# A change to a kernel

A Trainium2 kernel in raw Bass. Each change is traced through the code before it is run; then its result is given, and at the end why.

## The inputs

From the reference program:

~~~python
kernel_name = 'mk_lm_tower_d1_tok_ids512_r4_3dceb4'
~~~

The reference program's inputs, by name, type and shape:

~~~text
x: int32 [8, 512]
mask_BS_i1_0: int32 [8, 512]
itok_BS_0_999: int32 [8, 512]
itok_BS_0_63: int32 [8, 512]
mask_BS_i0_1: int32 [8, 512]
mask_BS_b0_1: bool [8, 512]
L0_tok_emb: float32 [128, 192]
L0_tok_Wq: float32 [2, 192, 192]
L0_tok_bq: float32 [2, 192]
L0_tok_Wk: float32 [2, 192, 192]
L0_tok_bk: float32 [2, 192]
L0_tok_Wv: float32 [2, 192, 192]
L0_tok_bv: float32 [2, 192]
L0_tok_Wo: float32 [2, 192, 192]
L0_tok_bo: float32 [2, 192]
L0_tok_W1: float32 [2, 768, 192]
L0_tok_b1: float32 [2, 768]
L0_tok_W2: float32 [2, 192, 768]
L0_tok_b2: float32 [2, 192]
L0_tok_g1: float32 [2, 192]
L0_tok_beta1: float32 [2, 192]
L0_tok_g2: float32 [2, 192]
L0_tok_beta2: float32 [2, 192]
L0_tok_gf: float32 [192]
L0_tok_betaf: float32 [192]
L0_tok_Wc: float32 [128, 192]
L0_tok_bc: float32 [128]
L0_attn_ind: float32 [128, 128]
L0_attn_a1_in_w: float32 [384, 128]
L0_attn_a1_in_b: float32 [384]
L0_attn_a1_out_w: float32 [128, 128]
L0_attn_a1_out_b: float32 [128]
L0_attn_a1_ln1_g: float32 [128]
L0_attn_a1_ln1_b: float32 [128]
L0_attn_a1_ln2_g: float32 [128]
L0_attn_a1_ln2_b: float32 [128]
L0_attn_a1_l1_w: float32 [512, 128]
L0_attn_a1_l1_b: float32 [512]
L0_attn_a1_l2_w: float32 [128, 512]
L0_attn_a1_l2_b: float32 [128]
L0_attn_a2_in_w: float32 [384, 128]
L0_attn_a2_in_b: float32 [384]
L0_attn_a2_out_w: float32 [128, 128]
L0_attn_a2_out_b: float32 [128]
L0_attn_a2_ln1_g: float32 [128]
L0_attn_a2_ln1_b: float32 [128]
L0_attn_a2_ln2_g: float32 [128]
L0_attn_a2_ln2_b: float32 [128]
L0_attn_a2_l1_w: float32 [512, 128]
L0_attn_a2_l1_b: float32 [512]
L0_attn_a2_l2_w: float32 [128, 512]
L0_attn_a2_l2_b: float32 [128]
L0_ffn_ln_g: float32 [128]
L0_ffn_ln_b: float32 [128]
L0_ffn_wg_group: float32 [128, 4]
L0_ffn_wg_inner: float32 [4, 128, 8]
L0_ffn_W1: float32 [4, 8, 128, 512]
L0_ffn_b1: float32 [4, 8, 512]
L0_ffn_W2: float32 [4, 8, 512, 128]
L0_ffn_b2: float32 [4, 8, 128]
L0_ffn_gln_g: float32 [4, 128]
L0_ffn_gln_b: float32 [4, 128]
~~~

## The kernel

This version passes the check below. Parts that the changes do not touch are left out, as marked.

~~~python
from collections import namedtuple
from contextlib import ExitStack
import itertools
import numpy as np
import concourse.bass as bass
from concourse import mybir
F32, F32R, BF16 = mybir.dt.float32, mybir.dt.float32r, mybir.dt.bfloat16
I32, U32, U8 = mybir.dt.int32, mybir.dt.uint32, mybir.dt.uint8
ALU, ACT, AX = mybir.AluOpType, mybir.ActivationFunctionType, mybir.AxisListType
P = 128
B, S = 8, 512
NT = S // P
VOCAB = 128
D, H, DH = 192, 12, 16
KT = 2
DP = D // KT
LAYERS, FF = 2, 768
FC = FF // P
E = 128
IH = E // DH
IF = 512 // P
G, X, XH = 4, 8, 512
XC = XH // P
W17 = DH + 1
# ... lines 25 to 28 left out
SLOTS = 4
XE = G * X
# ... lines 31 to 37 left out
class Phase:
# ... lines 39 to 47 left out
    def sem(self, name):
        self.sems.append(self.sem_ctx.enter_context(self.nc.semaphore(f"{self.name}_{name}")))
        return self.sems[-1]
    def leave(self, eng):
        eng.drain().then_inc(self.done, 1)
        eng.wait_ge(self.go, 1)
# ... lines 54 to 59 left out
Shared = namedtuple("Shared", "count tab ident onerow")
Fore = namedtuple("Fore", "steps at tensor sync gpsimd scalar vector")
class Chain:
    def __init__(self, eng, sem):
        self.eng, self.sem, self.n = eng, sem, 0
# ... lines 65 to 68 left out
    def after(self, n=None):
        self.eng.wait_ge(self.sem, self.n if n is None else n)
class Tiles:
    def __init__(self, ph, banks, order, name=""):
        self.banks, self.number = banks, {key: n for n, key in enumerate(order)}
# ... lines 74 to 84 left out
    def take(self, eng, key):
        n = self.number[key]
        eng.wait_ge(self.full[n % self.ring], n // self.ring + 1)
# ... lines 88 to 90 left out
    def wait_copied(self, eng, key):
        n = self.number[key]
        eng.wait_ge(self.free[n % self.ring], n // self.ring + 1)
# ... lines 94 to 100 left out
class Seam:
    def __init__(self, nc, ctx, outer):
        ph = Phase(nc, "seam", ctx, outer)
# ... lines 104 to 112 left out
        qk, qk_f32 = both("qk", 4 * KT * S)
        self.q_st = [ph.sb("q_st0", [P, H // 2, S], F32R), q_st1[:, :].rearrange("p (c q) -> p c q", q=S)]
        self.qk = qk[:, :].rearrange("p (c q) -> p c q", q=S)
        self.h = [rows[:, S * j:S * (j + 1)].rearrange("p (t e) -> p t e", e=E)
                  for rows, slots in ((qk_f32, range(4, 8)), (q_st1_f32, range(4, 6))) for j in slots]
        self.k_st = [ph.sb(f"k_st{j}", [P, H // 2 * (S + 4)], F32R) for j in range(2)]
# ... lines 119 to 127 left out
def embed(nc, a, outer, xs):
    with ExitStack() as ctx:
        ph = Phase(nc, "embed", ctx, outer, again=True)
        N = B * S
        HALF = N // 8
# ... lines 133 to 144 left out
        def _(sp):
            sp.dma_start(emb[:, :], a["emb"]).then_inc(loaded, 16)
            sp.dma_start(vocab[:, :], a["iota"]).then_inc(loaded, 16)
            for c in range(8):
                part = slice(c * HALF, c * HALF + HALF)
                sp.dma_start(ids[:, part], a["ids"][:, part]).then_inc(ids_in[c], 16)
# ... lines 151 to 156 left out
        def _(dve):
            dve.wait_ge(loaded, 32)
            for c in range(8):
                part = slice(c * HALF, c * HALF + HALF)
                dve.wait_ge(ids_in[c], 16)
                dve.tensor_copy(idsf[:, part], ids[:, part]).then_inc(casted, 1)
                dve.wait_ge(casted, c + 1)
                dve.tensor_scalar(onehot[:, part], idsf[:, part], vocab[:, 0:1], None,
# ... lines 165 to 181 left out
        def _(pe):
            for t in range(N // P // 2):
                pe.wait_ge(hot, t // 2 + 1)
                bank = tiles.claim(pe, t)
                for j in range(2):
                    tok = slice((2 * t + j) * P, (2 * t + j + 1) * P)
# ... lines 188 to 200 left out
def tower(nc, a, outer, shared, seam, xs, fore):
    with ExitStack() as ctx:
        ph = Phase(nc, "tower", ctx, outer, again=True)
        ITEMS, PAIRS, QUAD, PT, HALVES, LAG_V = LAYERS * B, NT * H // 2, 4, 6, 6, 4
# ... lines 205 to 221 left out
        qk = seam.qk[0:DP, :, :].rearrange("p (w k) q -> p w k q", k=KT)
        q_st, k_st = seam.q_st, [flat[:, :].rearrange("p (c q) -> p c q", q=S + 4) for flat in seam.k_st]
# ... lines 224 to 245 left out
        A_XT, A_QK, A_QG, A_SG, A_V, A_PGT, A_OG, B_OG1 = 0, (1, 2, 3, 4), 5, 6, (9, 10), 12, 23, 1
        C_OT, C_O, C_STAT, C_X1, C_UP, C_DOWN = 5, (7, 8), 9, 12, range(13, 19), range(19, 23)
        TILE_O, TILE_ROWS = 8, 9
        F_NORM, F_FINISH = 2, 3
        STEPS = range(-PAIRS, ITEMS * PAIRS + PAIRS + 6)
        loads_in = {(k, layer): ph.sem(f"{k}_in{layer}") for k in ("query", "proj", "ffn") for layer in range(LAYERS)}
        ident_in, consts_in = ph.sem("ident_in"), ph.sem("consts_in")
        consts_set, ones_in = ph.sem("consts_set"), ph.sem("ones_in")
        wq_scaled, o_clear = ph.sem("wq_scaled"), ph.sem("o_clear")
# ... lines 255 to 260 stand in the diff
        xb_ready, xb2_ready = ph.sem("xb_ready"), ph.sem("xb2_ready")
        moments, roots, normed = ([ph.sem(f"{n}{ln}") for ln in range(2)] for n in ("moments", "roots", "normed"))
        x_final = ph.sem("x_final")
        dve_chain, pool_chain = ph.sem("dve_chain"), ph.sem("pool_chain")
        block = ctx.enter_context(nc.Block())
        def blocks(i):
            return range(max(i - 1, 0), min(i + 2, NT))
# ... lines 268 to 273 left out
        def pair(g):
            n, p = divmod(g, PAIRS)
            return n, QUERY_TILES[p // (H // 2)], 2 * (p % (H // 2))
        def is_item(n):
            return 0 <= n < ITEMS
        def has_pair(g):
            return 0 <= g < ITEMS * PAIRS
        def by_vector(g, j):
            return g % 2 == 1 and j == 0
        def fore_step(g):
            return fore.steps[g - fore.at] if 0 <= g - fore.at < len(fore.steps) else None
        def tile_of(g, at):
            q, rest = divmod(g - at, H // 2)
# ... lines 287 to 292 stand in the diff
        def _(pe):
            pe.wait_ge(ident_in, 16)
            pe.wait_ge(consts_set, 6)
            pe.wait_ge(o_clear, 1)
            induced = fore.tensor(pe, obank_left=(o_free, NT * ITEMS))
            def turn(key, src, k):
                bank = dense.claim(pe, key)
                for t in range(NT):
                    mm = pe.transpose(bank[0:DP, t * P:t * P + P], src[:, t, k * DP:k * DP + DP], ident[:, :])
                dense.filled(mm, key)
            def by_rows(key, lhs, rhs, tiles_, kts):
                bank = dense.claim(pe, key)
                for j, t in enumerate(tiles_):
# ... lines 306 to 309 left out
            def before(m, p):
# ... lines 311 to 316 left out
                if p in A_QK:
                    w, c = divmod(A_QK.index(p), KT)
# ... lines 319 to 322 left out
                    bank = dense.claim(pe, ("qk", m, w, c))
# ... lines 324 to 326 left out
                    dense.filled(mm, ("qk", m, w, c))
                if p == A_SG:
                    pe.wait_ge(qg_ready, 4 * (m + 1))
# ... lines 330 to 332 left out
                    for c in range(KT):
                        for w, kw in ((0, 2), (1, 2), (0, 3)):
                            pe.matmul(bank[:, :], qg[:, w, c, :], qk[:, kw, c, :], start=(n == 0), stop=False)
# ... lines 336 to 338 left out
                if p in A_V:
                    t = A_V.index(p)
# ... lines 341 to 349 left out
                if p == A_PGT:
# ... lines 351 to 355 left out
                if p == A_OG:
# ... lines 357 to 359 left out
                    for t in range(NT):
                        mm = pe.matmul(bank[0:H, 0:D], pgT[:, t, :], v[j][:, t, :, 0:DH],
                                       start=(t == 0), stop=(t == NT - 1))
                    dense.filled(mm, ("og", m))
            def after(m, p):
# ... lines 365 to 369 left out
                if p in C_O:
                    for k in range(KT):
                        dense.wait_copied(pe, ("oT", m, k))
                    t = C_O.index(p)
# ... lines 374 to 378 left out
                if p in C_UP:
                    c = C_UP.index(p)
# ... lines 381 to 389 left out
                if p in C_DOWN:
                    t = C_DOWN.index(p)
                    if t == 0:
                        for c in range(FC):
                            dense.wait_copied(pe, ("up", m, c))
                    by_rows(("down", m, t), hid, w2, (t,), FC)
            for g in STEPS:
                n, p = divmod(g, PAIRS)
                if has_pair(g):
                    _, i, h0 = pair(g)
                    j = n % 2
# ... lines 401 to 409 stand in the diff
                                       stack(k_st[j], h0 + e)[:, first_key(i):first_key(i) + width(i)],
                                       start=True, stop=True)
                        scores.filled(mm, ("s", g, e))
                gq = g - LAG_V
                if g % 2 == 0 and has_pair(gq):
                    nq, i, h0 = pair(gq)
                    tq = gq // (H // 2)
# ... lines 417 to 423 left out
                    for jb, t in enumerate(bl):
# ... lines 425 to 430 left out
                if is_item(n + 1):
                    before(n + 1, p)
                if is_item(n) and p == B_OG1:
# ... lines 434 to 436 left out
                if is_item(n - 1):
# ... lines 438 to 460 left out
        def _(sp):
            def load_queries(layer):
                for dst, src in ((wqk, "wqk"), (cols, "cols")):
                    sp.dma_start(dst[layer][:], a[src][layer]).then_inc(loads_in["query", layer], 16)
            def load_projections(layer):
                for dst, src in ((wvo, "wvo"), (rows, "rows")):
                    sp.dma_start(dst[layer][:], a[src][layer]).then_inc(loads_in["proj", layer], 16)
            def load_ffn(layer):
                if layer:
                    sp.wait_ge(x_final, layer * B)
                for dst, src in ((w1, "w1"), (w2, "w2"), (b1c, "b1c"), (rows2, "rows2")):
                    sp.dma_start(dst[:], a[src][layer]).then_inc(loads_in["ffn", layer], 16)
            def restack(m):
                j, b = m % 2, m % B
                if m >= 2:
                    scores.take(sp, ("s", PAIRS * (m - 1) - 1, 1))
                for par in range(2):
                    p = 64 * par + 3 * DH
                    sp.dma_start(k_st[j][p:p + 1, :, :].bitcast(F32),
                                 a["kb"][b:b + 1, 0:1, :].broadcast_to([1, H // 2, S + 4])).then_inc(kb_in[j], 16)
                if m == 0:
                    for dst, src in ((headrow, "headrow"), (band, "band")):
                        sp.dma_start(dst[:], a[src]).then_inc(consts_in, 16)
                    load_ffn(0)
                    load_queries(1)
                    load_projections(1)
                for w in range(2):
                    for c in range(KT):
                        dense.wait_copied(sp, ("qk", m, w, c))
                    for part in (2 * w, 2 * w + 1):
# ... lines 491 to 497 stand in the diff
                            src = a["qk"][j, w].rearrange("(c par d) q -> par d c q", par=2, d=DH)
                            p = 64 * par + DH * row
                            sp.dma_start(buf[p:p + DH, :, c0:c0 + S].bitcast(F32), src[par])\
                                .then_inc(stacked[j][par], 16)
            def load_pad(m):
                if m:
# ... lines 504 to 515 left out
            induced = fore.sync(sp, tower_scores=[("s", PAIRS * n - 1, 1) for n in (ITEMS - 1, ITEMS)])
# ... lines 517 to 520 left out
        def _(pool):
# ... lines 522 to 525 left out
            for j in range(2):
                pool.memset(v[j][:, :, :, DH:W17], 1.0).then_inc(consts_set, 1)
# ... lines 528 to 536 left out
            for g in STEPS:
                n, p = divmod(g, PAIRS)
                if is_item(n) and p == 0:
# ... lines 540 to 546 left out
                    pool.tensor_tensor(xb[n % 2][:, :, :], xs[n % B][:, :, :],
                                       rows[layer][:, BO:BO + 1, :].broadcast_to([P, NT, D]), ALU.add)\
                        .then_inc(xb_ready, 1)
                if is_item(n - 2) and p == F_NORM - 1:
                    root(n - 2, 1)
                if is_item(n - 2) and p == F_FINISH:
# ... lines 553 to 555 left out
                    ch.mark(pool.tensor_tensor(x[:, :, :], x[:, :, :],
                                               rows2[:, G2:G2 + 1, :].broadcast_to([P, NT, D]), ALU.mult))
                    ch.after()
                    pool.tensor_tensor(x[:, :, :], x[:, :, :],
                                       rows2[:, BE2:BE2 + 1, :].broadcast_to([P, NT, D]), ALU.add)\
                        .then_inc(x_final, 1)
                if is_item(n + 1) and p == A_QG:
                    m = n + 1
                    for w in range(2):
                        for c in range(KT):
                            dense.wait_copied(pool, ("qk", m, w, c))
                    if m:
                        dense.take(pool, ("sg", m - 1))
                    for w in range(2):
                        for c in range(KT):
                            pool.tensor_scalar(qg[:, w, c, 0:H], heads[:, c, :], qk[:, w, c, 0:1].bitcast(F32),
                                               None, ALU.mult).then_inc(qg_ready, 1)
                if is_item(n - 1) and p == C_STAT + 1:
                    root(n - 1, 0)
                if is_item(n - 1) and p == C_X1:
                    m, layer = n - 1, (n - 1) // B
                    x, base = xs[m % B], xb[m % 2]
                    pool.wait_ge(normed[0], m + 1)
                    for row, op in ((G1, ALU.mult), (BE1, ALU.add), (B2, ALU.add)):
                        ins = pool.tensor_tensor(base[:, :, :], (x if row == G1 else base)[:, :, :],
                                                 rows[layer][:, row:row + 1, :].broadcast_to([P, NT, D]), op)
                        if row == B2:
                            ins.then_inc(xb2_ready, 1)
# ... lines 584 to 600 stand in the diff
                    nq = tq // NT
                    i = QUERY_TILES[tq % NT]
                    gc = 0 if left(i) else len(blocks(i)) * P
                    hs = slice(side * HALVES, side * HALVES + HALVES)
                    pool.wait_ge(expd, HALVES * (u + 1))
                    dense.wait_copied(pool, ("v0", nq))
                    if tq >= 2:
                        pool.wait_ge(o_tok, tokens_out(tq - 2))
                    r0 = HALVES * u % PR
                    pool.tensor_tensor(glob[:, tq % 2, hs, :], v0[:, nq % 2, hs, :],
                                       prob[:, r0:r0 + HALVES, gc:gc + 1].broadcast_to([P, HALVES, W17]), ALU.mult)\
# ... lines 612 to 616 left out
        def _(act):
            act.wait_ge(consts_set, 1)
            for j in range(2):
                for par in range(2):
                    p = 64 * par + 3 * DH
                    act.dma_start(q_st[j][p:p + 1, :, :].bitcast(F32).rearrange("o c (t q) -> o (c t) q", q=P),
                                  onesr[:, None, :].broadcast_to([1, H // 2 * NT, P])).then_inc(ones_in, 16)
            induced = fore.scalar(act, probT_left=(o_full, NT * ITEMS), kq_left=(qk_out, 64 * ITEMS),
                                  xT_left=("v", ITEMS - 1, 1))
            def relu(m, c):
                bank = dense.take(act, ("up", m, c))
                if m and c == 0:
                    dense.take(act, ("down", m - 1, NT - 1))
                dense.copied(act.activation(hid[:, c, :], bank[:, :], ACT.Relu, bias=b1c[:, c:c + 1]),
# ... lines 631 to 636 stand in the diff
                        hg = 2 * g + e
                        scores.wait_copied(act, ("s", g, e))
                        act.activation(prob[:, hg % PR, 0:width(i)], prob[:, hg % PR, 0:width(i)], ACT.Exp,
                                       bias=negmax[:, hg % PR:hg % PR + 1], scale=-1.0).then_inc(expd, 1)
                tq = tile_of(g, TILE_O)
                if tq is not None:
                    if tq >= 2:
# ... lines 644 to 646 left out
                if is_item(n + 1):
# ... lines 648 to 654 left out
                    if p in A_QK:
                        w, c = divmod(A_QK.index(p), KT)
                        bank = dense.take(act, ("qk", m, w, c))
                        act.wait_ge(wq_scaled, layer + 1)
                        if m and p == A_QK[0]:
                            act.wait_ge(qk_out, 64 * m)
                            dense.take(act, ("sg", m - 1))
                        act.activation(qk[:, 2 * w, c, :], bank[0:DP, :], ACT.Identity,
# ... lines 663 to 670 left out
                if is_item(n - 1):
# ... lines 672 to 686 left out
                    if p in C_UP and C_UP.index(p) % 2 == 0:
                        relu(m, C_UP.index(p))
# ... lines 689 to 700 left out
        def _(dve):
# ... lines 702 to 704 left out
            def scale_queries(layer):
                dve.wait_ge(loads_in["query", layer], 32)
                ch.mark(dve.tensor_scalar(cols[layer][:, 0, :], cols[layer][:, 0, :], DH ** -0.5, None, ALU.mult))
                dve.tensor_scalar(wqk[layer][:, 0, :, :], wqk[layer][:, 0, :, :], DH ** -0.5, None, ALU.mult)\
# ... lines 709 to 727 left out
            def gather(tq):
# ... lines 729 to 737 left out
                ch.mark(dve.reciprocal(orec[:, :], osum[:, :, DH]))
# ... lines 739 to 743 left out
                dve.tensor_tensor(x[:, i, :].rearrange("p (h d) -> p h d", d=DH), osum[:, :, 0:DH],
                                  orec[:, :, None].broadcast_to([P, H, DH]), ALU.mult).then_inc(o_tok, 1)
# ... lines 746 to 749 left out
            def before(m, p):
                layer, j = m // B, m % 2
                if p in A_QK:
                    w, c = divmod(A_QK.index(p), KT)
                    bank = dense.take(dve, ("qk", m, w, c))
                    dve.wait_ge(split_hi, m * 4 + w * KT + c + 1)
                    dense.copied(dve.scalar_tensor_tensor(
                        qk[:, 2 * w + 1, c, :], bank[0:DP, :], cols[layer][:, w, c:c + 1],
                        qk[:, 2 * w, c, :].bitcast(F32), ALU.add, ALU.subtract), ("qk", m, w, c))
# ... lines 759 to 766 left out
                if p in A_V:
                    t = A_V.index(p)
# ... lines 769 to 772 left out
                    dense.copied(dve.tensor_tensor(
                        v[j][:, 2 * t:2 * t + 2, :, 0:DH],
                        bank[:, 0:2 * D].rearrange("p (t h d) -> p t h d", t=2, d=DH),
                        rows[layer][:, BV:BV + 1, :].broadcast_to([P, 2, D])
                        .rearrange("p t (h d) -> p t h d", d=DH), ALU.add), ("v", m, t))
# ... lines 778 to 783 left out
                if p == A_PGT:
# ... lines 785 to 794 left out
            def after(m, p):
                layer, x, base = m // B, xs[m % B], xb[m % 2]
                if p in C_O:
                    t = C_O.index(p)
# ... lines 799 to 811 left out
                if p in C_UP and C_UP.index(p) % 2:
                    c = C_UP.index(p)
# ... lines 814 to 818 left out
                if p in C_DOWN:
                    t = C_DOWN.index(p)
# ... lines 821 to 826 left out
            induced = fore.vector(dve, x_final=(x_final, B + 1), xT_left=("v", ITEMS - 1, 1), kq_left=(qk_out, 64 * ITEMS))
            scale_queries(0)
            for g in STEPS:
                n, p = divmod(g, PAIRS)
                if g == PAIRS:
# ... lines 832 to 845 left out
                if is_item(n + 1):
                    before(n + 1, p)
                if is_item(n) and p == B_OG1:
# ... lines 849 to 852 left out
                if is_item(n - 1):
                    after(n - 1, p)
                if is_item(n - 2) and p == 0:
# ... lines 856 to 858 left out
                if is_item(n - 2) and p == F_NORM:
# ... lines 860 to 874 left out
def induce(nc, a, outer, shared, seam, xs):
    with ExitStack() as ctx:
        ph = Phase(nc, "induce", ctx, outer)
        PERIOD, PAIRS, QUAD, PT = 16, IH // 2, 4, 4
        A_STAT, A_NORM, A_X, A_H, A_MOM, A_X3 = -23, -21, -19, -17, -15, -13
        A_U, A_K, A_V, A_STORE, A_STACK = -11, -9, -8, -8, -6
# ... lines 881 to 888 left out
        SCATTER, ADDENDS = range(118, 134), 109
        FORE_END, FORE_AT = 24, LAYERS * B * NT * H // 2 - 17
        FORE = range(A_STAT, FORE_END)
        STEPS = range(FORE_END, (B - 1) * PERIOD + SCATTER[-1] + 1)
# ... lines 893 to 903 left out
        kq = seam.qk[:, 0:4, :]
        k1_st = [st[:, 0:PAIRS, :] for st in seam.q_st]
        q2_st = [flat[:, 0:PAIRS * S].rearrange("p (c q) -> p c q", q=S) for flat in seam.k_st]
        q1_st = [seam.q_st[0][:, PAIRS + j, :].rearrange("p (c q) -> p c q", q=P) for j in range(2)]
        k2_st = [flat[:, PAIRS * S:PAIRS * (S + P)].rearrange("p (c q) -> p c q", q=P) for flat in seam.k_st]
        q1, k2 = (seam.k_st[0][:, PAIRS * (S + P) + 2 * P * j:PAIRS * (S + P) + 2 * P * (j + 1)]
                  .rearrange("p (w q) -> p w q", q=P) for j in range(2))
        low1, low2 = (seam.k_st[1][0:n, PAIRS * (S + P) + 2 * P * j:PAIRS * (S + P) + 2 * P * (j + 1)]
                      .rearrange("p (w q) -> p w q", q=P) for j, n in enumerate((IH, IH * NT)))
        xT = seam.xT
        ident, count, tab = shared.ident, shared.count, shared.tab
# ... lines 915 to 933 left out
        early_in, wout_in, ffn_in, late_in = (ph.sem(n) for n in ("early_in", "wout_in", "ffn_in", "late_in"))
# ... lines 935 to 953 left out
        ROWS = 3 * DH
# ... lines 955 to 959 left out
        def restack(sp, buf, src_of, sem):
            for row in range(3):
                src = src_of(row).rearrange("(c par d) q -> par d c q", par=2, d=DH)
                for par in range(2):
                    p = 64 * par + DH * row
                    sp.dma_start(buf[p:p + DH, :, :].bitcast(F32), src[par]).then_inc(sem, 16)
        def pad_regions(eng, half_):
            for e in range(half_, XE, 2):
                at = eng.value_load(tail[0:1, e:e + 1], min_val=0, max_val=XE * REGION - TB)
                eng.dma_start(a["zs"][bass.ds(at, TB), :], a["padrows"]).then_inc(padded, 16)
# ... lines 970 to 985 left out
        def on_tensor(pe, obank_left=None):
# ... lines 987 to 1066 left out
            def pieces(m, p):
# ... lines 1068 to 1120 left out
                if p == UP1:
                    pe.wait_ge(ffn_in, FFN)
# ... lines 1123 to 1177 left out
                if p == GATE:
                    pe.wait_ge(late_in, LATE)
# ... lines 1180 to 1223 left out
        def on_sync(sp, tower_scores=None):
            def lower(at, m, buf, low):
                dense.wait_copied(sp, (("m1", "m2")[at], m))
                n = low.shape[0] // 2
                for par in range(2):
                    for part in range(2):
                        row = 64 * par + ROWS + part
                        sp.dma_start(buf[row:row + 1, :, :].bitcast(F32), low[par * n:par * n + n, part, :].bitcast(F32))\
                            .then_inc(low_in[at][m % 2], 16)
            def ones(j):
                for par in range(2):
                    for row in range(64 * par + ROWS, 64 * par + ROWS + 2):
                        for buf, n in ((k1_st[j], NT), (k2_st[j], 1)):
                            sp.dma_start(buf[row:row + 1, :, :].bitcast(F32).rearrange("r c (t q) -> r (c t) q", q=P),
                                         onesr[:, None, :].broadcast_to([1, PAIRS * n, P])).then_inc(ones_in[j], 16)
            def step(g):
                if g == A_STAT:
                    for dst, src in ((fcols, "fcols"), (wc, "wc"), (bc, "bc"), (ind, "ind"), (ecols, "ecols"),
                                     (win, "win"), (erows, "erows")):
                        sp.dma_start(dst, a[src]).then_inc(early_in, 16)
# ... lines 1244 to 1252 left out
                for m, p in items(g):
# ... lines 1254 to 1287 left out
                    if p == ADDENDS:
                        sp.wait_ge(x5_ready, m + 1)
                        for j, part in enumerate((h2, x5)):
                            sp.dma_start(a["base"][m, j], part[:, :, :]).then_inc(base_out, 16)
# ... lines 1292 to 1295 left out
        def on_gpsimd(pool, chain=0, v_left=None):
            if chain:
                for j in range(NV2):
                    pool.memset(v2[j][:, :, DH:W17], 1.0).then_inc(consts_set, 1)
# ... lines 1300 to 1318 left out
            def step(g):
                if v_left and g == A_STAT:
                    pool.memset(half, -0.5).then_inc(fore_set, 1)
                for j, at in enumerate((A_STAT, A_STAT + PERIOD)):
                    if v_left and g == at:
                        pool.wait_ge(v_left[0], v_left[1][j])
                        pool.memset(v1[j][:, :, :, DH:W17], 1.0).then_inc(fore_set, 1)
# ... lines 1326 to 1352 left out
                for m, p in items(g):
# ... lines 1354 to 1372 left out
                    if p == Z_ROWS:
                        zm = z[m % 2]
                        if m == 0:
                            pool.wait_ge(late_in, LATE)
# ... lines 1377 to 1381 left out
        def on_scalar(act, probT_left=None, kq_left=None, xT_left=None):
# ... lines 1383 to 1397 left out
            def pieces(m, p):
# ... lines 1399 to 1438 left out
                if p == UP1:
                    bank = dense.take(act, ("up1", m))
                    act.wait_ge(ffn_in, FFN)
# ... lines 1442 to 1482 left out
                if p == Z_T:
                    act.wait_ge(late_in, LATE)
# ... lines 1485 to 1525 left out
        def on_vector(dve, chain=0, x_final=None, xT_left=None, kq_left=None):
# ... lines 1527 to 1539 left out
            def normalise(k, m, dst, src, sem, n=NT, again=0):
# ... lines 1541 to 1562 left out
            def peaks(m, p):
                if p in S1:
                    if m and p == S1[0]:
                        dense.take(dve, ("m1", m - 1))
                    for head in (2 * S1.index(p), 2 * S1.index(p) + 1):
# ... lines 1568 to 1570 left out
                if p in S2:
                    if m and p == S2[0]:
                        dense.take(dve, ("m2", m - 1))
                    for head in (2 * S2.index(p), 2 * S2.index(p) + 1):
# ... lines 1575 to 1578 left out
            def row(j):
                return gs[:, j, :]
            def spread(j):
                return gs[:, j, :, None].broadcast_to([P, N5, X])
            def first(src, n, hot):
                done(dve.tensor_reduce(row(n), src, AX.X, ALU.max))
                done(dve.tensor_tensor(hot, src, spread(n), ALU.is_equal))
                done(dve.tensor_tensor(hot, hot, rank[:, None, :].broadcast_to([P, N5, X]), ALU.mult))
                done(dve.tensor_reduce(row(5), hot, AX.X, ALU.max))
# ... lines 1588 to 1595 left out
            def coefficients(m):
                dve.wait_ge(gexp_out, m + 1)
                done(dve.tensor_scalar(row(4), row(3), 1.0, None, ALU.add))
                done(dve.reciprocal(row(4), row(4)))
                done(dve.tensor_tensor(row(3), row(3), row(4), ALU.mult))
                if m:
                    dve.wait_ge(coef_out, 16 * m)
                for j, hot in enumerate((ga, gb)):
                    for k in range(2):
                        dve.tensor_tensor(parts[:, :, 2 * j + k, :], outer_(hot), weights(4 - k)[:, :, 0:G], ALU.mult)
                    ins = dve.tensor_tensor(coef[:, :, j * G:j * G + G], outer_(hot),
                                            weights(4 - j)[:, :, G:G + 1].broadcast_to([P, NT, G]), ALU.mult)
# ... lines 1608 to 1610 left out
                dve.tensor_reduce(z[m % 2][:, :, :, E + 1], parts[:, :, :, :], AX.X, ALU.add).then_inc(coef_set, 1)
            def ranks(m):
                bank = dense.take(dve, ("rank", m))
                done(dve.tensor_tensor(place[:, :, :], bank[:, 0:NT * XE].rearrange("p (t x) -> p t x", x=XE),
                                       count[:, None, :].broadcast_to([P, NT, XE]), ALU.add))
                dense.copied(dve.tensor_tensor(count[:, :], count[:, :], bank[:, NT * XE:(NT + 1) * XE], ALU.add),
                             ("rank", m))
                for k, hot in enumerate((ga, gb)):
# ... lines 1619 to 1621 left out
                dense.wait_copied(dve, ("rank", m))
            def slots(m):
                for j, hot in enumerate((ga, gb)):
                    for k in range(2):
                        done(dve.tensor_tensor(place[:, :, :].rearrange("p t (g x) -> p t g x", g=G),
                                               placed[:, k, :, :].rearrange("p t (g x) -> p t g x", g=G),
                                               outer_(hot)[:, :, :, None].broadcast_to(full), ALU.mult))
# ... lines 1629 to 1632 left out
            def pieces(m, p):
# ... lines 1634 to 1649 left out
                if p == A_H:
# ... lines 1651 to 1655 left out
                    dense.copied(dve.tensor_tensor(h[m % NH][:, :, :], bank[:, :].rearrange("p (t d) -> p t d", d=E),
                                                   bc[:, None, :].broadcast_to([P, NT, E]), ALU.add), ("logits", m))
# ... lines 1658 to 1666 left out
                if p == A_K:
                    for w, (key, blk, bias) in enumerate((("k1", 0, BK), ("q2", 1, BQ))):
                        dve.wait_ge(split_hi, 2 * m + w + 1)
                        low((key, m), kq[:, 2 * w + 1, :], kq[:, 2 * w, :], ecols[:, blk, bias:bias + 1])
                if p == A_V:
# ... lines 1672 to 1674 left out
                    values(("v1", m), v1[m % 2][:, :, :, 0:DH], erows[:, 0, BV:BV + 1, :], NT)
                if p == O1_ROWS:
# ... lines 1677 to 1680 left out
                    done(dve.reciprocal(orec[:, 0, :], o[:, :, DH]))
                    dense.copied(dve.tensor_tensor(o1[:, 0, :].rearrange("p (h d) -> p h d", d=DH), o[:, :, 0:DH],
                                                   orec[:, 0, :, None].broadcast_to([P, IH, DH]), ALU.mult), ("o1R", m))
# ... lines 1684 to 1702 left out
                if p == K2:
# ... lines 1704 to 1708 left out
                    values(("v2", m), v2[m % NV2][:, None, :, 0:DH], erows[:, 1, BV:BV + 1, :], 1)
                if p in O2_ROWS:
                    c = O2_ROWS.index(p)
# ... lines 1712 to 1716 left out
                    done(dve.reciprocal(rec, o[:, :, :, DH]))
                    dense.copied(dve.tensor_tensor(
                        o2[:, :, c * 4 * DH:(c + 1) * 4 * DH].rearrange("p t (h d) -> p t h d", d=DH),
                        o[:, :, :, 0:DH], rec[:, :, :, None].broadcast_to([P, NT, 4, DH]), ALU.mult), ("o2R", m, c))
# ... lines 1721 to 1752 left out
                if p == GATE:
# ... lines 1754 to 1758 left out
                    if m == 0:
                        dve.wait_ge(late_in, LATE)
                if p == GATE_1:
                    first(gates[:, :, :], 0, ga[:, :, :])
                    done(dve.scalar_tensor_tensor(gc[:, :, :], ga[:, :, :], -1e30, gates[:, :, :], ALU.mult, ALU.add))
                if p == GATE_2:
                    first(gc[:, :, :], 1, gb[:, :, :])
                    dve.tensor_tensor(row(2), row(1), row(0), ALU.subtract).then_inc(gexp_in, 1)
                    done(dve.tensor_tensor(gc[:, :, :], ga[:, :, :], gb[:, :, :], ALU.add))
                    if m:
                        dense.take(dve, ("rank", m - 1))
                    dve.tensor_tensor(chosen[:, :, :].rearrange("p t (g x) -> p t g x", g=G), inner(gc),
                                      outer_(gc)[:, :, :, None].broadcast_to(full), ALU.mult).then_inc(chosen_set, 1)
# ... lines 1772 to 1776 left out
            def step(g):
# ... lines 1778 to 1781 left out
                if g == I_STAT:
                    statistics(IND, ind, 1)
                    dve.tensor_scalar(win[:, :, 0, :], win[:, :, 0, :], DH ** -0.5, None, ALU.mult).then_inc(scaled, 1)
                    dve.tensor_scalar(ecols[:, :, BQ], ecols[:, :, BQ], DH ** -0.5, None, ALU.mult).then_inc(scaled, 1)
# ... lines 1786 to 1798 left out
        ph.ctx = ctx.enter_context(ExitStack())
        wout = ph.sb("wout", [E, 2, E])
        l1, l2 = ph.sb("l1", [E, 2, 512]), ph.sb("l2", [P, 2, IF, E])
        l1b = ph.sb("l1b", [P, 2, IF])
        gcols = ph.sb("gcols", [E, 2])
        wgate = ph.sb("wgate", [E, G + G * X])
        rank = ph.sb("rank", [P, X])
# ... lines 1806 to 1808 left out
        origin, bidx = ph.sb("origin", [P, XE]), ph.sb("bidx", [P, 1])
        blocks, upto = ph.sb("blocks", [P, XE]), ph.sb("upto", [P, XE])
        before, mine, first_ = ph.sb("before", [P, XE]), ph.sb("mine", [P, XE]), ph.sb("first", [P, XE])
# ... lines 1812 to 1833 left out
        parts = ph.sb("parts", [P, NT, SLOTS, G])
# ... lines 1835 to 1839 left out
        def _(pe):
            step = on_tensor(pe)
            for g in STEPS:
                step(g)
        @block.sync
        def _(sp):
            step = on_sync(sp)
            for g in STEPS:
# ... lines 1848 to 1854 left out
        @block.gpsimd
        def _(pool):
            step = on_gpsimd(pool, 1)
            for g in STEPS:
                step(g)
            for j in range(2):
                pool.wait_ge(scattered[j], 16 * NT * SLOTS * B // 2)
# ... lines 1862 to 1876 stand in the diff
        def _(dve):
            step, done = on_vector(dve, 1)
            for g in STEPS:
                step(g)
            dense.wait_copied(dve, ("rank", B - 1))
            dve.tensor_copy(tail[:, :], count[0:1, :]).then_inc(tail_set, 1)
            done(dve.tensor_tensor(blocks[:, :], count[:, :], origin[:, :], ALU.subtract))
            done(dve.tensor_tensor(over[:, :, :], blocks[:, :, None].broadcast_to([P, XE, B * S // TB]),
                                   steps[:, None, :].broadcast_to([P, XE, B * S // TB]), ALU.is_gt))
            done(dve.tensor_reduce(blocks[:, :], over[:, :, :], AX.X, ALU.add))
            done(dve.tensor_tensor(total[:, :, :], tri[:, :, :], blocks[:, None, :].broadcast_to([P, XE, XE]), ALU.mult))
            done(dve.tensor_reduce(upto[:, :], total[:, :, :], AX.X, ALU.add))
            done(dve.tensor_tensor(before[:, :], upto[:, :], blocks[:, :], ALU.subtract))
            done(dve.tensor_scalar(mine[:, :], upto[:, :], bidx[:, 0:1], None, ALU.is_le))
            done(dve.tensor_reduce(tabf[:, 0:1], mine[:, :], AX.X, ALU.add))
            done(dve.tensor_scalar(first_[:, :], before[:, :], bidx[:, 0:1], None, ALU.is_le))
            done(dve.tensor_tensor(first_[:, :], first_[:, :], mine[:, :], ALU.subtract))
            done(dve.tensor_scalar(before[:, :], before[:, :], -TB, None, ALU.mult))
            done(dve.tensor_scalar(bat[:, :], bidx[:, :], TB, None, ALU.mult))
# ... lines 1896 to 1904 left out
def experts(nc, a, outer, shared, stored):
    with ExitStack() as ctx:
        ph = Phase(nc, "experts", ctx, outer)
        N, NTT, TC = B * S, B * S // P, S // P
        HB = TB // P
        WW, ZB, YB, RB, MB = 6, 6, 4, 4, 3
# ... lines 1911 to 1931 left out
        HALVES = range(2)
# ... lines 1933 to 1950 left out
        def _(sp):
            for q in range(NBLK):
# ... lines 1953 to 1966 left out
                for at, dst, part, landed in ((8, out, 0, base_in), (16, addend, 1, addend_in)):
                    if q == at:
                        sp.dma_start(dst[:, :, :].rearrange("p (b t) d -> p b (t d)", b=B),
                                     a["base"][:, part].rearrange("b p t d -> p b (t d)")).then_inc(landed, 16)
# ... lines 1971 to 1988 left out
        def _(pool):
# ... lines 1990 to 2003 left out
            def pair_sums(b):
# ... lines 2005 to 2007 left out
                pairs = res[b % RB][:, :, :, :].rearrange("p t (j k) d -> p t j k d", k=2)
                pool.tensor_tensor(m[b % MB][:, :, :, :], pairs[:, :, :, 0, :], pairs[:, :, :, 1, :], ALU.add)\
# ... lines 2010 to 2079 left out
        def _(act):
# ... lines 2081 to 2086 left out
            act.dma_start(zcols[:, :], a["gcols"]).then_inc(zcols_in, 16)
# ... lines 2088 to 2113 left out
        def _(dve):
# ... lines 2115 to 2118 left out
            def base(b):
# ... lines 2120 to 2122 left out
                tokens = slice(TC * b, TC * b + TC)
                ch.mark(dve.tensor_tensor(out[:, tokens, :], out[:, tokens, :], addend[:, tokens, :], ALU.add))
            for q in range(NBLK + 1):
# ... lines 2126 to 2137 left out
                if q:
# ... lines 2139 to 2142 left out
                    down.copied(dve.tensor_tensor(y[q1 % YB][:, :, :], bank[:, 0:HB * E].rearrange("p (h d) -> p h d", h=HB),
                                                  w[q1 % WW][:, None, B2:B2 + E].broadcast_to([P, HB, E]), ALU.add),
# ... lines 2145 to 2152 left out
                if q < NBLK:
# ... lines 2154 to 2157 left out
                    step(dve.tensor_tensor(zh, rows[q % ZB][:, :, 0:E], zrows[:, 0:1, :].broadcast_to([P, HB, E]),
                                           ALU.mult))
                    dve.tensor_tensor(zh, zh, zrows[:, 1:2, :].broadcast_to([P, HB, E]), ALU.add)\
# ... lines 2161 to 2178 left out
            def mixed_in(b):
                mb, tt = m[b % MB], slice(TC * b, TC * b + TC)
                dve.wait_ge(normed, b + 1)
                for k in HALVES:
                    bank = up.take(dve, ("gl", b, k))
                    pairs = mb[:, 2 * k:2 * k + 2, :, :].rearrange("p t j d -> p (t j d)")
# ... lines 2185 to 2220 left out
    def both(f, axis=1):
# ... lines 2222 to 2284 left out
def build(nc, a):
# ... lines 2286 to 2288 left out
    with ExitStack() as outer:
# ... lines 2290 to 2292 left out
        shared = Shared(*(outer.enter_context(nc.sbuf_tensor(n, shape, dt)) for n, shape, dt in (
# ... lines 2294 to 2312 left out
~~~

## The check

Each version is built for the chip and then run in the instruction-level simulator with its race detector on. The run must end, and the outputs must be finite and agree with the reference within bounds. A version can fail by a data race, a semaphore race, a deadlock, NaN or inf, wrong values, a read of memory that it has not written, or a refusal by the build. The simulator fills memory that was never written with NaN and refuses most reads of bytes that still belong to an earlier tile.

## Change 1, to the kernel above

~~~diff
--- before.py
+++ after.py
@@ -255,6 +255,7 @@
         kb_in, pad_in = [ph.sem(f"kb_in{j}") for j in range(2)], ph.sem("pad_in")
         split_hi, qk_out = ph.sem("split_hi"), ph.sem("qk_out")
         stacked = [[ph.sem(f"stacked{j}{par}") for par in range(2)] for j in range(2)]
+        first_in, first_set = [ph.sem(f"first_in{c}") for c in range(3)], ph.sem("first_set")
         kglob, qg_ready, expd, glob_ready = ph.sem("kglob"), ph.sem("qg_ready"), ph.sem("expd"), ph.sem("glob_ready")
         o_full, o_free, o_tok = ph.sem("o_full"), ph.sem("o_free"), ph.sem("o_tok")
         pg_max, pg_norm = ph.sem("pg_max"), ph.sem("pg_norm")
@@ -287,6 +288,17 @@
             return q if rest == 0 and 0 <= q < ITEMS * NT else None
         def tokens_out(tq):
             return tq + 1 + (tq + 2) // NT
+        def stack_first(eng, par):
+            for c in range(3):
+                pairs = slice(2 * c, 2 * c + 2)
+                for buf, c0, parts in ((q_st[0], 0, (0, 1, 0)), (k_st[0], 2, (2, 2, 3))):
+                    for row, w in enumerate(parts):
+                        src = a["qk"][0, w].rearrange("(c par d) q -> par d c q", par=2, d=DH)
+                        p = 64 * par + DH * row
+                        eng.dma_start(buf[p:p + DH, pairs, c0:c0 + S].bitcast(F32), src[par][:, pairs, :])\
+                            .then_inc(first_in[c], 16)
+        def stacked_value(m):
+            return 16 * 6 * ((m + 1) // 2)
         def stack(buf, h):
             return buf[64 * (h % 2):64 * (h % 2) + 3 * DH + 1, h // 2, :]
         @block.tensor
@@ -401,9 +413,13 @@
                     if p == 0:
                         pe.wait_ge(ones_in, 64)
                         pe.wait_ge(kb_in[j], 32 * (n // 2 + 1))
+                    if p == 0 and n:
                         for par in range(2):
-                            pe.wait_ge(stacked[j][par], 16 * 6 * (n // 2 + 1))
-                        pe.wait_ge(kglob, 4 * (n + 1))
+                            pe.wait_ge(stacked[j][par], stacked_value(n))
+                        pe.wait_ge(kglob, 4 * n)
+                    if n == 0 and p in (0, 2, 4):
+                        pe.wait_ge(first_in[p // 2], 16 * 12)
+                        pe.wait_ge(first_set, 4 * (p // 2 + 1))
                     banks = [scores.claim(pe, ("s", g, e)) for e in range(2)]
                     for e, bank in enumerate(banks):
                         mm = pe.matmul(bank[:, 0:width(i)], stack(q_st[j], h0 + e)[:, i * P:i * P + P],
@@ -491,7 +507,9 @@
                         sp.dma_start(a["qk"][j, part].rearrange("(m p) q -> p m q", p=DP),
                                      qk[:, part, :, :].bitcast(F32)).then_inc(qk_out, 16)
                 sp.wait_ge(qk_out, 64 * (m + 1))
-                for par in range(2):
+                if m == 0:
+                    stack_first(sp, 0)
+                for par in range(2) if m else ():
                     for buf, parts in ((q_st[j], (0, 1, 0)), (k_st[j], (2, 2, 3))):
                         c0 = 0 if buf is q_st[j] else 2
                         for row, w in enumerate(parts):
@@ -584,17 +602,29 @@
                         else:
                             ch.mark(ins)
                             ch.after()
-                if is_item(n + 1) and p == PAIRS - 3:
+                if g in (-3, 1, 3):
+                    c = (-3, 1, 3).index(g)
+                    if c == 0:
+                        pool.wait_ge(qg_ready, 4)
+                    pool.wait_ge(first_in[c], 16 * 12)
+                    for par in range(2):
+                        part = k_st[0][64 * par:64 * par + 3 * DH, 2 * c:2 * c + 2, :]
+                        for c0 in (0, S + 2):
+                            pool.tensor_copy(part[:, :, c0:c0 + 2],
+                                             part[:, :, 2:3].bitcast(F32).broadcast_to([3 * DH, 2, 2]))\
+                                .then_inc(first_set, 1)
+                        pool.wait_ge(first_set, 4 * c + 2 * par + 2)
+                if n >= 0 and is_item(n + 1) and p == PAIRS - 3:
                     m, j = n + 1, (n + 1) % 2
                     pool.wait_ge(qg_ready, 4 * (m + 1))
                     for par in range(2):
-                        pool.wait_ge(stacked[j][par], 16 * 6 * (m // 2 + 1))
+                        pool.wait_ge(stacked[j][par], stacked_value(m))
                         part = k_st[j][64 * par:64 * par + 3 * DH, :, :]
                         for c0 in (0, S + 2):
                             pool.tensor_copy(part[:, :, c0:c0 + 2],
                                              part[:, :, 2:3].bitcast(F32).broadcast_to([3 * DH, H // 2, 2]))\
                                 .then_inc(kglob, 1)
-                        pool.wait_ge(kglob, 4 * m + 2 * par + 2)
+                        pool.wait_ge(kglob, 4 * (m - 1) + 2 * par + 2)
                 u, rest = divmod(g - 4, HALVES // 2)
                 if rest == 0 and 0 <= u < ITEMS * NT * 2:
                     tq, side = divmod(u, 2)
@@ -631,6 +661,9 @@
                              ("up", m, c))
             for g in STEPS:
                 n, p = divmod(g, PAIRS)
+                if g == A_PGT - PAIRS:
+                    act.wait_ge(qk_out, 64)
+                    stack_first(act, 1)
                 if has_pair(g):
                     _, i, _ = pair(g)
                     for e in range(2):
@@ -1862,15 +1895,17 @@
         @block.scalar
         def _(act):
             act.dma_start(wout[:, :, :], a["wout"]).then_inc(wout_in, 16)
-            for dst, src in ((l1, "l1"), (l1b, "l1b"), (l2, "l2")):
-                act.dma_start(dst[:], a[src]).then_inc(ffn_in, 16)
-            for dst, src in ((count, "count0"), (gcols, "gcols"), (wgate, "wgate"), (rank, "rank"),
+            ffn_loads = (l1, "l1"), (l1b, "l1b"), (l2, "l2")
+            late_loads = ((count, "count0"), (gcols, "gcols"), (wgate, "wgate"), (rank, "rank"),
                              (upper, "upper"), (ids, "ids0"), (steps, "steps"), (tri, "tri"), (origin, "count0"),
-                             (bidx, "iota")):
-                act.dma_start(dst[:], a[src]).then_inc(late_in, 16)
+                             (bidx, "iota"))
             step = on_scalar(act)
             for g in STEPS:
                 step(g)
+                for first, loads, landed in ((STEPS[0], ffn_loads, ffn_in), (STEPS[0] + 16, late_loads, late_in)):
+                    if 0 <= g - first < len(loads):
+                        dst, src = loads[g - first]
+                        act.dma_start(dst[:], a[src]).then_inc(landed, 16)
             act.wait_ge(tail_set, 1)
             pad_regions(act, 1)
         @block.vector
~~~

### Trace

1. The hunks, in order.
- Hunk 1 adds semaphores `first_in[0..2]` and `first_set`.
- Hunk 2 adds `stack_first`, which issues DMAs from `a["qk"][0, w]` into `q_st[0]` and `k_st[0]` two head pairs at a time on `first_in[c]`. It also adds `stacked_value(m)`.
- Hunk 3 (TensorE): the `stacked` and `kglob` waits skip item 0 and take new values. Item 0 waits on `first_in` and `first_set` at p = 0, 2, 4.
- Hunk 4 (SP): for m = 0 the full restack is replaced by `stack_first(sp, 0)`.
- Hunk 5 (GpSimd): the edge-column copies of item 0 move to g = -3, 1, 3 on `first_set`. The old block needs `n >= 0`, and its `kglob` value drops by 4.
- Hunk 6 (ScalarE): `stack_first(act, 1)` is issued at `g == A_PGT - PAIRS`, after `qk_out` reaches 64.
- Hunk 7 (`induce`, ScalarE): the `ffn_in` and `late_in` loads are spread over steps.

2. Constants. NT = 4 and H = 12, so PAIRS = 24, ITEMS = 16 and STEPS starts at -24. `A_PGT - PAIRS` = -12. `divmod(-3, 24)` = (-1, 21), which is the step where the old block ran for m = 0.

3. Shapes in `stack_first`. The rearranged source is [par 2, d 16, c 6, q 512], and `src[par][:, pairs, :]` is [16, 2, 512]. The destination `buf[p:p + DH, pairs, c0:c0 + S]` is [16, 2, 512]. For `k_st` it covers columns 2 to 513 of 516. Both sides are F32 after the bitcast, so no cast is asked of the SP or ACT queue. With par 0 from SP, par 1 from ACT and c = 0..2, rows 0-47 and 64-111 of all six pairs are written exactly once.

4. `first_in[c]`. Each engine issues 2 buffers × 3 rows = 6 DMAs per c, so two engines give 12 × 16 = 192. Both waiters ask for `16 * 12`. Could a partial count satisfy them? The Trainium skill, page "DMA: Bandwidth & Descriptors", warns that a shared semaphore can pass early on an intermediate value. Here 192 is the final total of each semaphore, so it means that all twelve DMAs have landed.

5. The ACT read of `a["qk"][0]`. `act.wait_ge(qk_out, 64)` stands before it, and SP stores 4 parts × 16 = 64 for m = 0. Could stores of m = 1 contribute to that 64? SP executes `sp.wait_ge(qk_out, 64 * (m + 1))` before it issues any, so the count passes through 64 alone. The existing `act.wait_ge(qk_out, 64 * m)` for m = 1 already uses the same value. The next write of `a["qk"][0]` is in `restack(2)`, behind `scores.take(sp, ("s", 23, 1))`. That score follows TensorE's waits on all three `first_in`, which orders the DRAM overwrite after ACT's reads.

6. Can ACT block at g = -12? `qk_out` needs the four `("qk", 0, w, c)` tiles copied, which ACT and DVE do at p = 1..4, that is g = -23..-20. SP's earlier waits in `restack(0)` are those same copies. The SP lines before `restack(0)` are left out. On the printed lines nothing that ACT does after g = -12 feeds this wait.

7. `stacked` values. Slot 0 now receives m = 2, 4, …, 14 and slot 1 receives m = 1, 3, …, 15, with 96 per restack and par.
- m = 1 gives 96, and m = 2 gives `(3 // 2)` = 1, so 96.
- m = 3 gives 192, and m = 4 gives 192.
- m = 14 gives 7 × 96, the seventh restack on slot 0. m = 15 gives 8 × 96, the eighth on slot 1.

Every value matches the count on its slot.

8. `kglob`. Item m ≥ 1 adds 4, so the total after item n is 4n, which is TensorE's new wait. GpSimd's own waits for m = 1 are 2 and 4, and for m = 15 they are 58 and 60. TensorE at n = 15 waits for 60, which is reached.

9. `first_set`. Each c adds 4. GpSimd waits for 2 and 4, then 6 and 8, then 10 and 12. TensorE waits for 4, 8 and 12. Is each of those a clean point? GpSimd itself stops at each of them before it issues further copies, so only one set of increments can meet each wait. The two copies of a par write columns 0-1 and 514-515 and read column 2, so the writes are disjoint from each other and from the read. The operands are SBUF, start at partition 0 or 64 and span 48 partitions.

10. TensorE's reads for item 0. At p < 6, `h0 = 2 * p`, and `stack` reads pair `h // 2` = p. So p = 0, 1 read pairs 0-1 (c = 0), p = 2, 3 read c = 1, and p = 4, 5 read c = 2. Each wait stands at the first p of its c, and from p = 6 on all three are passed. Row 48 of each half comes from `ones_in` and `kb_in`, still waited on at p = 0. Can these reads overlap a later write? While TensorE reads pairs 0-1, the DMAs and copies of c = 1 and c = 2 touch other pairs, which are other byte ranges of the partition.

11. Is there a cycle between TensorE at g = 2, 4 and GpSimd at g = 1, 3? GpSimd has to pass g = 0..3.
- At g = 0 it runs the `xb` add, whose waits (lines 540 to 546) are left out.
- The `n - 2` and `n - 1` branches are not items yet, and `A_QG` for item 1 is at g = 5.
- The `glob` block first fires at g = 4 (u = 0). At g = 1, u = -1 is excluded.

The copies at g = 1 and g = 3 wait only on `first_in`, which DMAs issued long before will fill. None of the printed waits depends on TensorE work at g ≥ 2.

12. Removed waits for m = 0. `pool.wait_ge(qg_ready, 4)` is kept at c = 0, and the `stacked` wait is replaced by `first_in`. The overwrite of slot 0 by `restack(2)` follows score ("s", 23, 1), which follows `first_set` reaching 12, so GpSimd's copies are finished by then. The later reuse of `q_st` and `k_st` in `induce` sits behind the last scores.

13. `induce` loads. STEPS starts at 24. The ffn loads go out after steps 24, 25 and 26, and the ten late loads after steps 40 to 49. The totals on `ffn_in` and `late_in` are unchanged. Could ACT wait for a load that it has not yet issued? `act.wait_ge(ffn_in, FFN)` is at `UP1`, `act.wait_ge(late_in, LATE)` is at `Z_T`, and other engines wait at `UP1`, `GATE` and `Z_ROWS`. A hang needs `UP1` ≤ 26, or a late waiter at step 49 or earlier. The lines that set these constants are left out. The printed neighbours are `ADDENDS` = 109 and `SCATTER` from 118. STEPS runs to 7 × 16 + 133 = 245, so every load is issued.

14. Readers of the delayed buffers. `rank` is read in `first`, at `GATE_1` and `GATE_2`, which follow DVE's `late_in` wait at `GATE` for m = 0. `count` is read in `ranks`, and `origin`, `steps`, `tri` and `bidx` after the loop, all later on DVE. The waits are on the full totals, so issuing the loads later delays these readers without unordering them.

15. Weighing. No printed line yields a fault. Every new count closes on a full total or on a point where the producer stops itself. The riskiest new access is TensorE's read of pairs 2-5 of `k_st[0]` while SP, ACT and GpSimd still fill them. It is closed by `pe.wait_ge(first_in[p // 2], 16 * 12)` together with `pe.wait_ge(first_set, 4 * (p // 2 + 1))`. The open points are the unprinted step constants of `induce` and the room for four more semaphores, whose total cannot be formed. The forecast is that this version passes.

Verdict before the run: it passes the check (chance of passing: 80 in 100).

### Result

The version passed the check.

## Why change 1 passed

A near version failed with a data race:

~~~text
RaceCondition: Serialization hazard (Pool instruction with Q7 core 0 reading SBUF partitions 64-79 then Pool instruction with Q7 core 4 reading SBUF partitions 64-79): the earlier instruction is Pool instruction #19 and engine Pool is only synchronized with Pool instructions through #15 when the current instruction issues; two Q7 cores both reading, or both writing, the same 16 SBUF partitions at the same time can corrupt data and hang the Pool engine (seen on trn2 hardware). Make the Pool engine wait for the earlier instruction's completion before it issues the current one.
Earlier instruction:
[cut]
~~~

From that version to this one:

~~~diff
--- before.py
+++ after.py
@@ -614,4 +614,5 @@
                                              part[:, :, 2:3].bitcast(F32).broadcast_to([3 * DH, 2, 2]))\
                                 .then_inc(first_set, 1)
+                        pool.wait_ge(first_set, 4 * c + 2 * par + 2)
                 if n >= 0 and is_item(n + 1) and p == PAIRS - 3:
                     m, j = n + 1, (n + 1) % 2
~~~

The tightest spot is the new GpSimd edge copies. For par = 1 the operand `k_st[0][64 * par:64 * par + 3 * DH, ...]` starts at partition 64, so Q7 core 0 serves partitions 64-79. A full-width Pool instruction that starts at partition 0 serves them with core 4.

The deciding rule comes from the message: two Q7 cores reading, or writing, the same 16 partitions at once can corrupt data and hang the engine. The Trainium skill, "GPSIMD Engine Reference", adds that consecutive Pool instructions are no barrier between cores.

`pool.wait_ge(first_set, 4 * c + 2 * par + 2)` closes it. At par = 1 it waits for 4, 8 and 12, so the shifted copies complete before the next Pool instruction issues. At par = 0 it waits for 2, 6 and 10, which also holds the shifted copies back until earlier full-width work has completed (not run separately).

The near version lacked this wait. Its message has Pool synchronized through #15 and the earlier instruction at #19. That likely fits `pool.wait_ge(qg_ready, 4)` followed by the four copies of c = 0. The core 4 reader is likely the `xb` add at g = 0.

The older copies were protected by the `kglob` wait in the same position.

On a chip. No chip run of this version is shown, and a pass in the simulator leaves that open.

The trace in hindsight. Step 9 held the deciding line, but for a partial reason: it credited GpSimd's `first_set` waits with clean semaphore counts and missed the core hazard at start partition 64. Step 15 therefore ranked TensorE's read as riskiest.

Step 11 is false in "wait only on `first_in`": the par = 1 copies also stand behind `first_set` at 6 and 10. These are GpSimd's own increments, so no cycle follows.

The other counts hold: 192, 7 × 96, 8 × 96, 58, 60, 245.

Steps 6, 11, 13 and 14 rested on left-out lines. The pass settles, for the build and the simulator, that the four semaphores fit and that the delayed `induce` loads cause no hang.

To carry over. When a change adds or moves GpSimd compute instructions whose operand starts above partition 0, count the Q7 cores from that start partition.
